# A change to a kernel

A Trainium2 kernel in raw Bass. Each change is traced through the code before it is run; then its result is given, and at the end why.

## The inputs

From the reference program:

~~~python
kernel_name = 'mk_vit_tower_cls_d4_tok_img256_r4_ffa447'
~~~

The reference program's inputs, by name, type and shape:

~~~text
x: float32 [2, 64, 128, 64]
cls_tok: float32 [1, 1, 64]
L0_tok_W: float32 [64, 1152]
L0_attn_x_mix: float32 [6, 64]
L0_attn_W_r: float32 [64, 64]
L0_attn_W_k: float32 [64, 64]
L0_attn_W_v: float32 [64, 64]
L0_attn_W_o: float32 [64, 64]
L0_attn_A_w: float32 [64, 64]
L0_attn_B_w: float32 [64, 64]
L0_attn_b_w: float32 [64]
L0_attn_A_a: float32 [64, 64]
L0_attn_B_a: float32 [64, 64]
L0_attn_b_a: float32 [64]
L0_attn_A_g: float32 [64, 128]
L0_attn_B_g: float32 [128, 64]
L0_attn_k_k: float32 [64]
L0_attn_k_a: float32 [64]
L0_attn_r_k: float32 [64]
L0_attn_gn_w: float32 [64]
L0_attn_gn_b: float32 [64]
L0_ffn_attention_mask: float32 [8, 1, 1, 1024]
L0_ffn_wr: float32 [64, 1]
L0_ffn_br: float32 [1]
L0_ffn_w1: float32 [64, 256]
L0_ffn_b1: float32 [256]
L0_ffn_w2: float32 [256, 64]
L0_ffn_b2: float32 [64]
L1_attn_Wq: float32 [64, 64]
L1_attn_bq: float32 [64]
L1_attn_Wk: float32 [64, 64]
L1_attn_bk: float32 [64]
L1_attn_Wv: float32 [64, 64]
L1_attn_bv: float32 [64]
L1_ffn_ln1_w: float32 [64]
L1_ffn_ln2_w: float32 [64]
L1_ffn_wq: float32 [64, 64]
L1_ffn_wk: float32 [32, 64]
L1_ffn_wv: float32 [32, 64]
L1_ffn_wo: float32 [64, 64]
L1_ffn_router_w: float32 [8, 64]
L1_ffn_w1: float32 [8, 170, 64]
L1_ffn_w2: float32 [8, 64, 170]
L1_ffn_w3: float32 [8, 170, 64]
L2_attn_w_qkv: float32 [192, 64]
L2_attn_w_proj: float32 [64, 64]
L2_attn_qn_w: float32 [2]
L2_attn_kn_w: float32 [2]
L2_ffn_router_w: float32 [32, 64]
L2_ffn_router_b: float32 [32]
L2_ffn_W1: float32 [32, 64, 16]
L2_ffn_b1: float32 [32, 16]
L2_ffn_W2: float32 [32, 16, 64]
L2_ffn_b2: float32 [32, 64]
L3_attn_wq: float32 [512, 65]
L3_attn_wv: float32 [512, 65]
L3_attn_wk: float32 [8, 64]
L3_attn_fanout_w: float32 [64, 65]
L3_attn_a2a: int32 [255]
L3_ffn_gate_w: float32 [64, 8]
L3_ffn_gate_b: float32 [8]
L3_ffn_w1: float32 [8, 64, 256]
L3_ffn_b1: float32 [8, 256]
L3_ffn_w2: float32 [8, 256, 64]
L3_ffn_b2: float32 [8, 64]
~~~

## The kernel

This version passes the check below. Parts that the changes do not touch are left out, as marked.

~~~python
from contextlib import ExitStack
import numpy as np
import concourse.bass as bass
from concourse import mybir
ALU = mybir.AluOpType
ACT = mybir.ActivationFunctionType
F32 = mybir.dt.float32
I32 = mybir.dt.int32
BF16 = mybir.dt.bfloat16
AX = mybir.AxisListType
B = 2
D = 64
# ... lines 13 to 16 left out
PADSEQ = P * NT
# ... lines 18 to 30 left out
        self.eng, self.sem, self.n = eng, sem, 0
# ... lines 32 to 91 left out
    c["c_half"] = np.stack([half == 0, half == 1], 1).astype(np.float32)
    win = np.zeros((128, 47), np.float32)
    win[:64, 15] = 1.0
    win[64:, 31] = 1.0
    c["c_window"] = win
    own, rows = np.zeros((128, OWN), np.float32), np.zeros((OWN, 128), np.float32)
    maxed = np.array([MAXED[4 * (r % 16) + r // 32] for r in range(128)])
    for k in range(3):
        for h in range(2):
            own[64 * h:64 * h + 64, 32 * k + h] = -1.0
            rows[32 * k + h] = maxed & (half == h)
    c["c_own"], c["c_rows"] = own, rows
    ex = np.zeros((64, 8 * 170), np.float32)
    for k in range(24):
        ex[k, (k % 8) * 170:(k % 8 + 1) * 170] = 1.0
    c["c_expand"] = ex
    return c
def bc(ap, n):
    return ap.unsqueeze(1).to_broadcast([ap.shape[0], n, ap.shape[1]])
def bcl(ap, w):
    return ap.unsqueeze(2).to_broadcast([ap.shape[0], ap.shape[1], w])
class Core:
    def __init__(self, nc, A, ctx):
        self.nc, self.A, self.ctx = nc, A, ctx
# ... lines 116 to 121 stand in the diff
        return (ctx or self.ctx).enter_context(self.nc.sbuf_tensor(name, shape, dt))
    def sem(self, name):
        self.sems.append(self.nc.alloc_semaphore(name=name))
        return self.sems[-1]
    def recycle_semaphores(self):
        with self.nc.Block() as block:
            @block.gpsimd
# ... lines 129 to 134 stand in the diff
    for g in range(NG):
        if free is not None:
            free(g)
        for j in range(3):
            ins = nc.tensor.transpose(K.ps[0:cols, g, j * rows:(j + 1) * rows], src(3 * g + j),
                                      K.ident[0:rows, 0:rows])
        ins.then_inc(done, 1)
def pair_transposes(nc, K, x, done):
    for u in range(T // 2):
        ins = nc.tensor.transpose(K.ps[:, u // 3, (u % 3) * P:(u % 3 + 1) * P],
                                  x[:, 2 * u:2 * u + 2, :].rearrange("p a b -> p (a b)"), K.ident[0:P, 0:P])
        if u % 3 == 2:
            ins.then_inc(done, 1)
def layernorm_dve(nc, dve, link, x, out, tmp, st, var_ready, std_ready, eps=1e-5):
    w = x.shape[2]
    link(nc.vector.tensor_reduce(st[:, 0, :], x, AX.X, ALU.add))
    link(nc.vector.tensor_scalar(st[:, 0, :], st[:, 0, :], 1.0 / w, None, ALU.mult))
    link(nc.vector.tensor_tensor(out, x, bcl(st[:, 0, :], w), ALU.subtract))
    link(nc.vector.tensor_tensor(tmp, out, out, ALU.mult))
    link(nc.vector.tensor_reduce(st[:, 1, :], tmp, AX.X, ALU.add))
    nc.vector.tensor_scalar(st[:, 1, :], st[:, 1, :], 1.0 / w, eps, ALU.mult, ALU.add).then_inc(var_ready, 1)
    dve.wait_ge(std_ready, 1)
    link(nc.vector.reciprocal(st[:, 3, :], st[:, 2, :]))
    link(nc.vector.tensor_tensor(out, out, bcl(st[:, 3, :], w), ALU.mult))
def root_act(nc, act, st, var_ready, std_ready, n=1):
    act.wait_ge(var_ready, n)
    nc.scalar.activation(st[:, 2, :], st[:, 1, :], ACT.Sqrt).then_inc(std_ready, 1)
class ProjectionInputs:
    LOADS = 12
    ORDER = ((0, "W_r", 0, 64), (2, "W_k", 64, 64), (3, "W_v", 128, 64), (1, "A_w", 192, 64),
             (4, "A_a", 256, 64), (5, "A_g", 320, 128))
    def __init__(self, K, ctx):
        sb = lambda n, s: K.sb("rf_" + n, s, ctx=ctx)
        self.x2, self.xc, self.tmp = sb("x2", [P, T, 128]), sb("xc", [P, T, 64]), sb("tmp", [P, NT, 64])
        self.st, self.mix = sb("st", [P, 4, T]), sb("mix", [128, 6])
        self.WA, self.BB, self.BG = sb("WA", [128, 512]), sb("BB", [128, 128]), sb("BG", [128, 64])
# ... lines 171 to 177 stand in the diff
        pool.wait_ge(self.nil, 2)
        pool.wait_ge(self.b_in, 48)
    def load(self, nc, sp, A):
        for half in range(2):
            rows = slice(64 * half, 64 * half + 64)
            for _, name, c, n in self.ORDER:
                sp.dma_start(self.WA[rows, c:c + n], A["L0_attn_" + name]).then_inc(self.w_in, 16)
            with nc.allow_non_contiguous_dma(reason="six columns"):
                sp.dma_start(self.mix[rows, :], A["L0_attn_x_mix"].rearrange("i d -> d i")).then_inc(self.mix_in, 16)
        sp.wait_ge(self.nil, 1)
        sp.dma_start(self.BB[0:64, 0:64], A["L0_attn_B_w"]).then_inc(self.b_in, 16)
        sp.dma_start(self.BB[64:128, 64:128], A["L0_attn_B_a"]).then_inc(self.b_in, 16)
        sp.dma_start(self.BG[:], A["L0_attn_B_g"]).then_inc(self.b_in, 16)
    def mixed(self, nc, dve, link):
        dve.wait_ge(self.mix_in, 32)
        link(nc.vector.tensor_scalar(self.mix[0:64, :], self.mix[0:64, :], -1.0, 1.0, ALU.mult, ALU.add))
        dve.wait_ge(self.w_in, 16 * self.LOADS)
        for i, _, c, n in self.ORDER:
            link(nc.vector.tensor_scalar(self.WA[:, c:c + n], self.WA[:, c:c + n], self.mix[:, i:i + 1], None,
                                         ALU.mult))
    def variance(self, nc, link, h, b, var_ready):
        t = slice(NT * b, NT * b + NT)
        x, st = self.xc[:, t], self.st
        link(nc.vector.tensor_reduce(st[:, 0, t], h[:, t], AX.X, ALU.add))
# ... lines 202 to 218 left out
def stage_embed(nc, K, A, R):
    with ExitStack() as ctx:
        sb = lambda n, s: K.sb("em_" + n, s, ctx=ctx)
        sem = lambda n: K.sem("em_" + n)
# ... lines 223 to 227 left out
        XT = sb("XT", [128, COLS])
        w_in, id_in, x_in, pad_ok, cls_in = (sem("w_in"), sem("id_in"), [sem("x_in0"), sem("x_in1")], sem("pad_ok"),
                                             sem("cls_in"))
        wc_ps, wc_sb = sem("wc_ps"), sem("wc_sb")
        emb_ps, emb_sb, tr_ps, edge_ok = sem("emb_ps"), sem("emb_sb"), sem("tr_ps"), sem("edge_ok")
        h_ok, chain, var_ready, std_ready = sem("h_ok"), sem("chain"), sem("var"), sem("std")
        ps = K.ps
        x = A["x"]
        with nc.Block() as block:
            @block.sync
            def _(sp):
                W = A["L0_tok_W"].rearrange("(a g) (s c) -> g s a c", g=4, c=64)
                for g in range(4):
                    for twice in range(2):
                        sp.dma_start(WS[18 * g:18 * g + 18, :, twice], W[g]).then_inc(w_in, 16)
                sp.dma_start(dft[:], A["c_dft"]).then_inc(w_in, 16)
                for b in range(2):
                    sp.dma_start(xs[0:64, b], x[b, :, 0:72, :]).then_inc(x_in[b], 16)
                    sp.dma_start(xs[64:128, b, 0:64], x[b, :, 64:128, :]).then_inc(x_in[b], 16)
                sp.dma_start(K.ident[:], A["c_ident"]).then_inc(id_in, 16)
                sp.dma_start(id2[:], A["c_ident2"]).then_inc(id_in, 16)
                for b in range(2):
                    sp.dma_start(XT[0:64, b * PADSEQ:b * PADSEQ + 1],
                                 A["cls_tok"][0, 0, :].unsqueeze(1)).then_inc(cls_in, 16)
# ... lines 252 to 258 stand in the diff
                    act.wait_ge(wc_ps, i + 1)
                    nc.scalar.copy(Wc[:, :, 32 * i:32 * i + 32].rearrange("p l o -> p o l"),
                                   ps[:, 2 + i, :].rearrange("p (o l) -> p o l", l=16)).then_inc(wc_sb, 1)
                for g in range(NG):
                    act.wait_ge(tr_ps, g + 1)
                    nc.scalar.copy(K.h[:, 3 * g:3 * g + 3, :].rearrange("p a b -> p (a b)"),
                                   ps[0:P, g % 3, 0:192]).then_inc(h_ok, 1)
                    if g == 2:
                        R.root(nc, act, 0, var_ready, std_ready)
            @block.vector
            def _(dve):
                link = Chain(dve, chain)
                for b in range(2):
                    nc.vector.memset(XT[64:128, b * PADSEQ:b * PADSEQ + 1], 0.0)
                    nc.vector.memset(XT[:, b * PADSEQ + SEQ:(b + 1) * PADSEQ], 0.0).then_inc(edge_ok, 1)
                for b in range(2):
                    dve.wait_ge(x_in[b], 32)
                    nc.vector.tensor_copy(xs[64:128, b, 64:72],
                                          xs[64:128, b, 63:64, :].to_broadcast([64, 8, 64])).then_inc(pad_ok, 1)
                for b in range(2):
                    for half in range(2):
                        dve.wait_ge(emb_ps, b + 1)
                        XV = XT[:, b * PADSEQ + 1:b * PADSEQ + SEQ].rearrange("p (v n) -> p v n", n=16)
                        nc.vector.tensor_copy(XV[:, :, 8 * half:8 * half + 8],
                                              ps[:, 4 + 2 * b + half, :].rearrange("p (n v) -> p v n", v=64)
                                              ).then_inc(emb_sb, 1)
                    if b == 0:
                        R.mixed(nc, dve, link)
                        dve.wait_ge(h_ok, 3)
                        R.variance(nc, link, K.h, 0, var_ready)
                    else:
                        link(R.normed(nc, dve, link, 0, std_ready))
# ... lines 291 to 327 left out
def stage_rwkv(nc, K, A):
    outer = ExitStack()
    with outer:
        sb = lambda n, s: K.sb("rw_" + n, s, ctx=outer)
# ... lines 332 to 335 left out
        with ExitStack() as front:
            R = ProjectionInputs(K, front)
            stage_embed(nc, K, A, R)
            rwkv_projections(nc, K, A, TM, pre, R)
# ... lines 340 to 350 left out
def rwkv_projections(nc, K, A, TM, pre, R):
    with ExitStack() as ctx:
        sb = lambda n, s: K.sb("rp_" + n, s, ctx=ctx)
        sem = lambda n: K.sem("rp_" + n)
        ps = K.ps
        WA, BB, BG, S, x2 = R.WA, R.BB, R.BG, R.S, R.x2
# ... lines 357 to 365 left out
        with nc.Block() as block:
# ... lines 367 to 375 left out
            def _(dve):
                link = Chain(dve, chain)
                R.variance(nc, link, K.h, 1, var_ready)
                R.normed(nc, dve, link, 1, std_ready).then_inc(x_ready, 1)
# ... lines 380 to 395 left out
            def _(act):
# ... lines 397 to 400 left out
                R.root(nc, act, 1, var_ready, std_ready)
# ... lines 402 to 454 left out
def rwkv_scaled(nc, K, A, TM, QT, BK, Y, bonus, F, pre):
    with ExitStack() as ctx:
        sb = lambda n, s: K.sb("rs_" + n, s, ctx=ctx)
        sem = lambda n: K.sem("rs_" + n)
        ps, ident = K.ps, K.ident
# ... lines 460 to 480 left out
        with nc.Block() as block:
# ... lines 482 to 522 left out
                act.wait_ge(cum_ps, 3)
                nc.scalar.activation(three(E3), ps[0:P, 3:6, 0:384], ACT.Exp).then_inc(e_ok, 1)
                act.wait_ge(cum_ps, 6)
                nc.scalar.activation(three(E1), ps[0:P, 0:3, 0:384], ACT.Exp).then_inc(e_ok, 1)
                nc.scalar.activation(three(E2), ps[0:P, 0:3, 0:384], ACT.Exp, scale=-1.0).then_inc(e_ok, 1)
                act.wait_ge(scaled, 1)
                nc.scalar.copy(KK2[:, :, 1], KK).then_inc(kk_twice, 1)
                act.wait_ge(scaled, 2)
                nc.scalar.copy(Rt2[:, :, 1], Rt).then_inc(r_twice, 1)
                for t in range(T):
                    act.wait_ge(tr_ps, t + 1)
                    nc.scalar.copy(flat(QT[:, t]), ps[:, t % 4, 0:GRP]).then_inc(tr_sb, 1)
                nc.scalar.activation(Y[:, :, 64:128], KK, ACT.Identity, scale=-1.0)
                act.wait_ge(f_sum, 1)
                nc.scalar.activation(F[:], F[:], ACT.Exp).then_inc(f_ok, 1)
            @block.tensor
            def _(pe):
                pe.wait_ge(c_in, 112)
                pe.wait_ge(gated, 1)
                for m in (1, 0):
                    for q in range(3):
                        nc.tensor.matmul(ps[0:P, 3 * m + q, 0:384], rel[:, m, :], TM[:, 6 * q:6 * q + 6, W_],
                                         start=True, stop=True).then_inc(cum_ps, 1)
                for c in range(NT):
                    for b in range(2):
# ... lines 548 to 553 stand in the diff
                for t in range(T):
                    if t >= 4:
                        pe.wait_ge(tr_sb, t - 3)
                    for j, src in enumerate((KK2, Rt2, BK)):
                        ins = nc.tensor.transpose(ps[:, t % 4, j * P:(j + 1) * P], flat(src[:, t]), ident[0:P, 0:P])
                    ins.then_inc(tr_ps, 1)
def rwkv_chunks(nc, K, A, TM, QT, Bt, Kt, Y, F, O, pre):
    with ExitStack() as ctx:
        sb = lambda n, s: K.sb("rc_" + n, s, ctx=ctx)
        ps, ident = K.ps, K.ident
        sem = lambda n: K.sem("rc_" + n)
        M4 = sb("M4", [P, T, 4, P])
        XF = sb("XF", [P, T, P])
        mask4, half, c_in = pre["mask4"], pre["half"], pre["chunks_in"]
        sub, eye = half[:, 6], half[:, 7]
        by_ps, by_sb = sem("bv_ps"), sem("bv_sb")
        flat = lambda a: a.rearrange("p a b -> p (a b)")
        LOW, HIGH, HB = slice(0, 64), slice(64, P), P - 64
        with ExitStack() as inner:
            si = lambda n, s: K.sb("rc_" + n, s, ctx=inner)
            XC = si("XC", [P, T, 2, 64])
            NL = si("NL", [P, 2, T, 64])
            T1 = si("T1", [P, NT, 2, 64])
            qk_ps, m_ok, xs_ok, x0, nl_ok, pch = (sem("qk_ps"), sem("m_ok"), sem("xs_ok"), sem("x0"), sem("nl"),
                                                  sem("pool_chain"))
# ... lines 579 to 582 left out
            with nc.Block() as block:
                @block.tensor
                def _(pe):
                    for t in range(T):
                        if t >= 4:
                            pe.wait_ge(m_ok, t - 3)
                        bank = 2 * (t % 4)
                        for k in range(2):
                            h = slice(64 * k, 64 * k + 64)
                            nc.tensor.matmul(ps[0:P, bank + k, 0:2 * P], QT[h, t, 2, :], flat(QT[h, t, 0:2, :]),
                                             start=True, stop=True)
                        nc.tensor.matmul(ps[0:P, bank, 2 * P:3 * P], QT[0:64, t, 0, :], QT[0:64, t, 2, :],
# ... lines 595 to 653 left out
                def _(dve):
                    tt = nc.vector.tensor_tensor
                    dve.wait_ge(c_in, 32)
                    for t in range(T):
                        dve.wait_ge(qk_ps, t + 1)
                        bank = 2 * (t % 4)
                        tt(M4[:, t].rearrange("p (a b) c -> p a (b c)", a=2), ps[0:P, bank:bank + 2, 0:2 * P],
                           mask4[:].rearrange("p (a b) c -> p a (b c)", a=2), ALU.mult)
                        tt(XC[LOW, t, 0, :], ps[LOW, bank, 228:292], sub[LOW], ALU.mult)
                        tt(XC[HIGH, t, 0, 0:HB], ps[HIGH, bank, 292:292 + HB], sub[HIGH, 0:HB],
# ... lines 664 to 829 left out
        sb = lambda n, s: K.sb("ro_" + n, s, ctx=ctx)
        sem = lambda n: K.sem("ro_" + n)
        ps = K.ps
# ... lines 833 to 884 left out
class LinearInputs:
    H, LOADS = 8, 14
    def __init__(self, K, ctx):
        sb = lambda n, s: K.sb("li_" + n, s, ctx=ctx)
# ... lines 889 to 892 left out
    def fill(self, nc, pool):
        for k, (a, v) in enumerate(((self.wb[:], 0.0), (self.lone[:], 0.0), (self.WT[:], 0.0), (self.lone[0:1], 1.0))):
            if k:
                pool.wait_ge(self.nil, k)
            nc.gpsimd.memset(a, v).then_inc(self.nil, 1)
# ... lines 898 to 908 left out
        I = LinearInputs(K, ctx)
        depths(nc, K, A, I)
        linear_attention(nc, K, A, I)
def depths(nc, K, A, I):
# ... lines 913 to 916 left out
    with ExitStack() as ctx:
        sb = lambda n, s: K.sb("md_" + n, s, ctx=ctx)
        sem = lambda n: K.sem("md_" + n)
        ps = K.ps
# ... lines 921 to 923 left out
        before = sb("before", [P, P])
# ... lines 925 to 941 left out
        with nc.Block() as block:
# ... lines 943 to 956 left out
            def _(pool):
                nc.gpsimd.memset(ones[:], 1.0).then_inc(ones_ok, 1)
                I.fill(nc, pool)
# ... lines 960 to 1029 left out
            def _(pe):
# ... lines 1031 to 1055 left out
                        ins = nc.tensor.matmul(ps[:, HID_BANK[n] + h, 0:GRP], w1[r, m * 128:m * 128 + 128],
                                               XT[r, g * GRP:(g + 1) * GRP], start=True, stop=True)
                    ins.then_inc(hid_ps, 1)
                for g in range(3):
                    pe.wait_ge(hid_sb, max(4, 2 * g + 2))
                    for k in range(2):
                        for h in range(2):
                            ins = nc.tensor.matmul(ps[64 * h:64 * h + 64, 2 + g, 0:GRP], w2[:, k],
                                                   HT[:, k, h, g * GRP:(g + 1) * GRP], start=k == 0, stop=k == 1,
                                                   skip_group_check=True)
                    ins.then_inc(y_ps, 1)
                for u in range(PAIRS):
                    if u % 3 == 0:
                        pe.wait_ge(y_sb, u // 3 + 1)
                    ins = nc.tensor.transpose(ps[0:P, 5 + u // 3, (u % 3) * 128:(u % 3 + 1) * 128],
                                              YT[:, u * P:(u + 1) * P], K.ident[:])
                    if u % 3 == 2:
                        ins.then_inc(back_ps, 1)
                pe.wait_ge(ones_ok, 1)
                for t in range(T):
                    b, j = t // NT, t % NT
                    if j == 0:
                        pe.wait_ge(pool_ok, POOLED * (b + 1))
                    for i in range(POOLED):
# ... lines 1080 to 1085 stand in the diff
    PART = (slice(0, EARLY), slice(EARLY, NT))
    with ExitStack() as ctx:
        sb = lambda n, s: K.sb("la_" + n, s, ctx=ctx)
        sem = lambda n: K.sem("la_" + n)
        ps = K.ps
        xn, tmp, st = sb("xn", [P, T, 64]), sb("tmp", [P, T, 64]), sb("st", [P, 4, T])
        x2 = sb("x2", [P, NT, B, 64])
        Win, WT, wb, lone, bmask, fold = I.Win, I.WT, I.wb, I.lone, I.bmask, I.fold
        XT = sb("XT", [128, PADSEQ])
        XE = sb("XE", [128, 128])
        q = sb("q", [128, NT, 128])
        k = sb("k", [128, H, 128])
        v1 = sb("v1", [128, H, 129])
        edge = sb("edge", [128, 2, 128])
        qs = sb("qs", [128, 3, NT * H])
        kmT = sb("kmT", [128, H])
        ones8 = sb("ones8", [H, 128])
        gm, ke, ee, e2 = sb("gm", [H, 16]), sb("ke", [H, 16]), sb("ee", [H, 16]), sb("e2", [H, 2, 128])
        ve = sb("ve", [H, 17])
        D, L = sb("D", [H, 128]), sb("L", [H, 128])
        G, R = sb("G", [128, H, 128]), sb("R", [128, H, 17])
        rsum = sb("rsum", [128, 1])
        cx = sb("cx", [128, B, H, 8])
        blk = sb("blk", [P, NT, 128])
# ... lines 1110 to 1113 left out
        ones_ok, xe_ok, q_ps, q_sb, e_ps, e_sb = (sem("ones_ok"), sem("xe_ok"), sem("q_ps"), sem("q_sb"),
                                                  sem("e_ps"), sem("e_sb"))
# ... lines 1116 to 1127 left out
        with nc.Block() as block:
# ... lines 1129 to 1156 left out
            def _(dve):
# ... lines 1158 to 1180 left out
                for a in range(2):
                    dve.wait_ge(q_sb, (1, 3)[a])
# ... lines 1183 to 1191 left out
                dve.wait_ge(e_sb, 1)
# ... lines 1193 to 1216 left out
                for i in range(3):
# ... lines 1218 to 1222 left out
                    nc.vector.tensor_copy(R[:, s, 16], gram[:, :, 128])
                    nc.vector.tensor_reduce(R[:, s, 0:16], G[:, s].rearrange("p g (h x) -> p g x h", x=16), AX.X,
# ... lines 1225 to 1239 left out
            def _(act):
# ... lines 1241 to 1249 left out
                for i in range(2):
                    act.wait_ge(q_ps, i + 1)
                    nc.scalar.copy(q[:, 4 * i:4 * i + 4].rearrange("p i c -> p (i c)"), ps[:, 6 + i, :]).then_inc(q_sb, 1)
                act.wait_ge(e_ps, 1)
                nc.scalar.copy(q[:, 8], ps[:, 0, 0:128]).then_inc(q_sb, 1)
                nc.scalar.copy(edge[:].rearrange("p a c -> p (a c)"), ps[:, 0, 128:384]).then_inc(e_sb, 1)
# ... lines 1256 to 1275 left out
            def _(pe):
# ... lines 1277 to 1282 left out
                def bias_q(bank):
                    nc.tensor.matmul(ps[:, bank, :].rearrange("p (i c) -> p i c", i=4), lone[:], bc(wb[:, 0], 4),
                                     start=True, stop=False, skip_group_check=True)
                def bias_kv(bank):
                    nc.tensor.matmul(ps[:, bank, :].rearrange("p (g c) -> p g c", g=2), lone[:],
                                     bc(wb[:, 1:3].rearrange("p a c -> p (a c)"), 2), start=True, stop=False,
                                     skip_group_check=True)
                for bank in (6, 7):
                    bias_q(bank)
                for bank in (1, 2):
                    bias_kv(bank)
# ... lines 1294 to 1305 left out
                                           skip_group_check=True)
                    if i % 4 == 3:
                        ins.then_inc(q_ps, 1)
                nc.tensor.matmul(ps[:, 0, 0:384], lone[:], wb[:].rearrange("p a c -> p (a c)"), start=True, stop=False,
                                 skip_group_check=True)
                pe.wait_ge(xe_ok, 1)
                nc.tensor.matmul(ps[:, 0, 0:384], XE[:], WT[:].rearrange("p a c -> p (a c)"), start=False, stop=True,
                                 skip_group_check=True).then_inc(e_ps, 1)
                bias_kv(4)
                for g in range(H):
                    o = ps[:, 1 + g // 2, (g % 2) * 256:(g % 2) * 256 + 256].rearrange("p (a c) -> p a c", a=2)
                    for late, h0, h1 in ((0, g, H), (1, 0, g)):
                        if h1 > h0:
                            c0 = 128 * g + late
                            ins = nc.tensor.matmul(o[:, :, 16 * h0:16 * h1], XT[:, c0:c0 + 128],
                                                   WT[:, 1:3, 16 * h0:16 * h1], start=False, stop=True,
                                                   skip_group_check=True)
                    if g % 2:
                        ins.then_inc(kv_ps, 1)
                for g in range(H):
                    if g % 2 == 0:
                        pe.wait_ge(k_sb, g // 2 + 1)
                    if g == 4:
                        pe.wait_ge(q_sb, 1)
# ... lines 1330 to 1340 stand in the diff
                    if g == 0:
                        pe.wait_ge(v_sb, 4)
                    ins = nc.tensor.matmul(ps[:, 1 + g // 3, (g % 3) * 129:(g % 3) * 129 + 129], k[:, g], v1[:, g],
                                           start=True, stop=True)
                    if g in (2, 5, 7):
                        ins.then_inc(gr_ps, 1)
                pe.wait_ge(l_ok, 1)
                nc.tensor.matmul(ps[:, 4, 0:17], L[:], ve[:], start=True, stop=False)
                for g in range(H):
                    if g % 3 == 0:
                        pe.wait_ge(r_ok, g // 3 + 1)
                    ins = nc.tensor.matmul(ps[:, 4, 0:17], fold[:, 112 - 16 * g:240 - 16 * g], R[:, g],
                                           start=False, stop=(g == H - 1))
                ins.then_inc(cx_ps, 1)
                pe.wait_ge(loaded, 16 * H)
                pe.wait_ge(e_sb, 1)
                for i in range(NT):
                    ins = nc.tensor.transpose(ps[:, QT_BANKS[i // 3], (i % 3) * P:(i % 3 + 1) * P], blk[:, i],
                                              K.ident[0:P, 0:P])
                    if i % 3 == 2:
                        ins.then_inc(qt_ps, 1)
                pe.wait_ge(cx_ok, B)
                for g in range(3):
                    pe.wait_ge(qt_sb, g + 1)
# ... lines 1365 to 1422 left out
def gqa_prepare(nc, K, A, x2, Q6, QT, KT, V1, WoT, W):
    with ExitStack() as ctx:
        sb = lambda n, s, dt=F32: K.sb("ga_" + n, s, dt, ctx=ctx)
        sem = lambda n: K.sem("ga_" + n)
        ps = K.ps
# ... lines 1428 to 1441 left out
        qkv_ps, qkv_sb, z_ok, q6_ok, k6_ok, t_ps, t_act, t_dve = (
            sem("qkv_ps"), sem("qkv_sb"), sem("zeros"), sem("q6_ok"), sem("k6_ok"), sem("t_ps"), sem("t_act"),
# ... lines 1444 to 1446 left out
        with nc.Block() as block:
# ... lines 1448 to 1487 left out
            def _(dve):
# ... lines 1489 to 1501 left out
                dve.wait_ge(qkv_sb, T // 2)
# ... lines 1503 to 1528 left out
            def _(act):
# ... lines 1530 to 1540 left out
                for u in range(T // 2):
                    act.wait_ge(qkv_ps, u + 1)
                    nc.scalar.copy(qkv[:, 2 * u:2 * u + 2].rearrange("p a b -> p (a b)"),
                                   ps[0:P, 3 + u % 4, 0:256]).then_inc(qkv_sb, 1)
# ... lines 1545 to 1551 left out
            def _(pe):
# ... lines 1553 to 1559 left out
                for u in range(T // 2):
                    pe.wait_ge(tr_sb, u // 3 + 1)
                    if u >= 4:
                        pe.wait_ge(qkv_sb, u - 3)
                    nc.tensor.matmul(ps[0:P, 3 + u % 4, 0:256], XT[:, u // 3, (u % 3) * P:(u % 3 + 1) * P],
                                     WT[:].rearrange("p k o -> p (k o)"), start=True, stop=True).then_inc(qkv_ps, 1)
                pe.wait_ge(qkv_sb, T // 2)
# ... lines 1567 to 1577 left out
def gqa_maxima(nc, K, A, Q6, QT, KT, W):
    NH = 4
    with ExitStack() as ctx:
        sb = lambda n, s, dt=F32: K.sb("gm_" + n, s, dt, ctx=ctx)
        sem = lambda n: K.sem("gm_" + n)
        ps = K.ps
# ... lines 1584 to 1602 left out
        with nc.Block() as block:
# ... lines 1604 to 1639 left out
            def _(act):
                act.wait_ge(W.rows_in, 64)
                for m in range(WSTEPS):
                    bank = 6 + m % 2
                    act.wait_ge(W.turned, m + 1)
                    if m < 3:
                        w = min(512, W.HID - 512 * m)
                        ins = nc.scalar.activation(W.w13[:, 512 * m:512 * m + w], ps[:, bank, 0:w], ACT.Copy,
                                                   scale=W.lnc[:, 0:1])
                    elif m == 3:
                        ins = nc.scalar.copy(W.w2T[:, 0:8].rearrange("p a b -> p (a b)"), ps[:, bank, :])
                    else:
                        nc.scalar.copy(W.w2T[:, 8:10].rearrange("p a b -> p (a b)"), ps[:, bank, 0:128])
                        nc.scalar.copy(W.w2T[0:W.rows[-1], 10], ps[0:W.rows[-1], bank, 128:192])
                        ins = nc.scalar.activation(W.rT[:], ps[:, bank, 192:200], ACT.Copy, scale=W.lnc[:, 0:1])
# ... lines 1655 to 1661 left out
            def _(pe):
                def turn_weights(m):
                    bank = 6 + m % 2
# ... lines 1665 to 1668 left out
                    if m < 3:
                        for k in range(4):
                            c = 4 * m + k
                            if c < W.NCH:
                                r = W.rows[c]
                                ins = nc.tensor.transpose(ps[:, bank, 128 * k:128 * k + r], W.win[0:r, c],
                                                          K.ident[0:r, 0:r])
                    else:
                        for c in range(8) if m == 3 else range(8, W.NCH):
                            r = W.rows[c]
                            ins = nc.tensor.transpose(ps[0:r, bank, 64 * (c % 8):64 * (c % 8) + 64],
                                                      W.w2in[:, 128 * c:128 * c + r], K.ident[0:64, 0:64])
                        if m == 4:
                            ins = nc.tensor.transpose(ps[:, bank, 192:200], W.rin[:].rearrange("p a b -> p (a b)"),
# ... lines 1683 to 1707 left out
def gqa_attend(nc, K, A, QT, KT, V1, WoT, x2):
# ... lines 1709 to 1719 left out
    with ExitStack() as ctx:
        sb = lambda n, s, dt=F32: K.sb("gt_" + n, s, dt, ctx=ctx)
        sem = lambda n: K.sem("gt_" + n)
        ps = K.ps
# ... lines 1724 to 1731 left out
        with nc.Block() as block:
            @block.gpsimd
            def _(pool):
                for n, (b, c, j, hp) in enumerate(units):
                    if j >= 3 * c:
                        pool.wait_ge(exp_ok, n + 1)
                        d = PT[:, n % 4, :, 0:P]
                        nc.gpsimd.affine_select(out=d, in_=d, compare_op=ALU.is_ge, fill=0.0, base=0,
# ... lines 1740 to 1826 left out
def moe_top2(nc, K, A, x2, W):
    NE, HID, NCH, rows = W.NE, W.HID, W.NCH, W.rows
    KW = 64
    with ExitStack() as ctx:
        sb = lambda n, s, dt=F32: K.sb("mt_" + n, s, dt, ctx=ctx)
        sem = lambda n: K.sem("mt_" + n)
        ps = K.ps
# ... lines 1834 to 1845 left out
        H = sb("H", [128, 4, GRP])
# ... lines 1847 to 2023 left out
        sb = lambda n, s, dt=F32: K.sb("pa_" + n, s, dt, ctx=ctx)
# ... lines 2025 to 2034 left out
def pairs_prepare(nc, K, A, Q12, K12, V1, qk, wpT):
    with ExitStack() as ctx:
        sb = lambda n, s, dt=F32: K.sb("pp_" + n, s, dt, ctx=ctx)
        sem = lambda n: K.sem("pp_" + n)
        ps = K.ps
# ... lines 2040 to 2052 left out
        qkv_ps, qkv_sb, ones_ok, zero_ok, m_ok, r_ok = (sem("qkv_ps"), sem("qkv_sb"), sem("ones"), sem("zeros"),
                                                        sem("m_ok"), sem("r_ok"))
        hi_ok, rest_ok, mid_ok = sem("hi_ok"), sem("rest_ok"), sem("mid_ok")
# ... lines 2056 to 2059 left out
        with nc.Block() as block:
# ... lines 2061 to 2071 left out
            def _(dve):
# ... lines 2073 to 2077 left out
                def means(c):
                    t, n = GROUPS[c]
                    g = slice(t, t + n)
                    dve.wait_ge(qkv_sb, 3 * c + 3)
# ... lines 2082 to 2085 left out
                def scale(c):
# ... lines 2087 to 2099 left out
                    nc.vector.tensor_copy(slot(K12, t, n, 0), half(qk, t, n, 64)).then_inc(hi_ok, 1)
                    dve.wait_ge(hi_ok, c + 1)
# ... lines 2102 to 2119 left out
            def _(act):
# ... lines 2121 to 2140 left out
                for u in range(9):
# ... lines 2142 to 2145 left out
                    nc.scalar.copy(qk[:, 2 * u:2 * u + 2, :], both[:, :, 0:128]).then_inc(qkv_sb, 1)
# ... lines 2147 to 2154 left out
                    nc.scalar.copy(slot(K12, t, n, 1), half(sq, t, n, 64)).then_inc(mid_ok, 1)
                    nc.scalar.copy(slot(Q12, t, n, 3), half(sq, t, n, 0))
                    nc.scalar.copy(slot(K12, t, n, 3), half(sq, t, n, 64))
                    for k in (1, 4):
                        nc.scalar.copy(slot(Q12, t, n, k), slot(Q12, t, n, 0))
                    for k in (2, 5):
                        nc.scalar.copy(slot(K12, t, n, k), slot(K12, t, n, 0))
            @block.tensor
            def _(pe):
                pe.wait_ge(c_in, 64)
                for i in range(3):
                    nc.tensor.transpose(ps[0:64, 7, 64 * i:64 * i + 64], W3[:, i], K.ident[0:64, 0:64])
                nc.tensor.transpose(ps[0:64, 7, 192:256], wp[:], K.ident[0:64, 0:64]).then_inc(wt_ps, 1)
                pe.wait_ge(x_ok, 1)
                transposes(nc, K, lambda t: xn[:, t], P, 64, tr_ps)
                pe.wait_ge(wt_sb, 2)
                for u in range(9):
                    if u < 8:
                        pe.wait_ge(tr_sb, ((u // 4) * PADSEQ + 256 * (u % 4) + 255) // GRP + 1)
                    else:
                        pe.wait_ge(last_sb, 1)
                        pe.wait_ge(qkv_sb, 1)
                    for i in range(2):
                        c0 = (u // 4) * PADSEQ + (2 * (u % 4) + i) * 128
# ... lines 2179 to 2184 stand in the diff
    steps = [[(0, 0, 0, 0, 512)],
             [(0, 1, 0, 128, 384), (0, 3, 384, 384, 128)],
             [(0, 2, 0, 256, 256), (1, 6, 256, 256, 256)]]
    steps += [[(1, j, 0, 0, 512)] for j in range(5)]
    steps += [[(1, 5, 0, 128, 384), (1, 7, 384, 384, 128)]]
    per = len(steps)
    diag = {0: (0,), 1: (0, 384), 2: (0, 256), 7: (0,), 8: (0, 384)}
    RING = 4
    N = BH * per
    TURNS = {0: ("q", 0), 1: ("q", 1), 2: ("k", 0), 3: ("k", 1), 4: ("y", 0), 5: ("y", 1), 6: ("y", 2)}
    YTILES = ((0, 3), (3, 6), (6, 8))
    LAST_STEP = 4 * per + 8
    def turns_at(n):
        bh, s = n // per, n % per
        found = []
        if s in TURNS:
            which, i = TURNS[s]
            owner = bh - 1 if which == "y" else bh + 1
            if 0 <= owner < BH:
                found.append((owner, which, i))
        if n == LAST_STEP:
            found.append((0, "last", 0))
        return found
    FIRST = [(0, which, i) for which in "qk" for i in range(2)]
# ... lines 2209 to 2212 left out
    with ExitStack() as ctx:
        sb = lambda n, s, dt=F32: K.sb("pt_" + n, s, dt, ctx=ctx)
        sem = lambda n: K.sem("pt_" + n)
        ps = K.ps
# ... lines 2217 to 2230 left out
        with nc.Block() as block:
# ... lines 2232 to 2235 left out
            def _(dve):
# ... lines 2237 to 2281 left out
                for n in range(N + per):
# ... lines 2283 to 2292 left out
                    if n < N and s in diag:
                        dve.wait_ge(exp_ok, 2 * n + 2)
                        for c0 in diag[s]:
                            d = PT[:, n % RING, :, c0:c0 + 128]
# ... lines 2297 to 2387 left out
def pairs_project(nc, K, A, Yt, YL, wpT):
    with ExitStack() as ctx:
        sb = lambda n, s, dt=F32: K.sb("po_" + n, s, dt, ctx=ctx)
        sem = lambda n: K.sem("po_" + n)
        ps = K.ps
# ... lines 2393 to 2395 left out
        with nc.Block() as block:
            @block.tensor
            def _(pe):
# ... lines 2399 to 2408 left out
                for g in range(NG):
                    pe.wait_ge(yt_sb, (1, 2, 2, 3, 4, 4)[g])
                    for j in range(3):
                        c0 = (3 * g + j) * P
                        ins = nc.tensor.matmul(ps[0:P, (5 + g) % 8, j * 64:(j + 1) * 64], flat[:, c0:c0 + P], wpT[:],
# ... lines 2414 to 2429 left out
def stage_switch(nc, K, A, D):
# ... lines 2431 to 2436 left out
    with ExitStack() as ctx:
        sb = lambda n, s, dt=F32: K.sb("sw_" + n, s, dt, ctx=ctx)
        sem = lambda n: K.sem("sw_" + n)
        ps = K.ps
# ... lines 2441 to 2447 left out
        H, OT = sb("H", [128, RING, GRP]), sb("OT", [128, 2, GRP])
# ... lines 2449 to 2456 left out
        with nc.Block() as block:
# ... lines 2458 to 2472 left out
            def _(pool):
# ... lines 2474 to 2482 left out
                D.fill(nc, pool)
# ... lines 2484 to 2549 left out
                    act.wait_ge(dn_ps, (g + 1) * NCH)
                    act.wait_ge(bk_ok, g) if g else None
                    nc.scalar.copy(OT[:, g % 2], ps[:, 4 + g % 2, 0:GRP]).then_inc(dn_sb, 1)
                for g in range(NG):
                    for c in range(0, NCH, 2):
                        n = g * NCH + c
                        act.wait_ge(up_ps, n + 1)
                        if n >= RING:
                            act.wait_ge(dn_ps, n - RING + 1)
                        nc.scalar.activation(H[:, n % RING], ps[:, n % 4, 0:GRP], ACT.Relu).then_inc(re_act, 1)
                    if g:
                        out(g - 1)
                out(NG - 1)
                D.evict(nc, act, ps)
            @block.tensor
            def _(pe):
                transposes(nc, K, lambda t: K.h[:, t], P, 64, tr_ps)
                pe.wait_ge(r_ok, 1)
                nc.tensor.transpose(ps[0:64, 6, 0:E], rin[:], K.ident[0:E, 0:E]).then_inc(rw_ps, 1)
                pe.wait_ge(rw_sb, 1)
                for p in range(PARTS):
                    pe.wait_ge(tr_sb, NG if p == 2 else 2 * p + 2)
                    for i in range(SIX):
                        t = SIX * p + i
                        ins = nc.tensor.matmul(ps[0:P, LBANK[p], i * E:(i + 1) * E], XT[0:64, t * P:(t + 1) * P], rwT[:],
# ... lines 2575 to 2580 stand in the diff
                                                  K.ident[0:P, 0:P])
                    ins.then_inc(xo_ps, 1)
                pe.wait_ge(w1_ok, 1)
                def down(n):
                    g, c = n // NCH, n % NCH
                    pe.wait_ge(re_dve if n % 2 else re_act, n // 2 + 1)
                    if c == 0:
                        pe.wait_ge(xo_sb, NG)
                    if c == 0 and g >= 2:
                        pe.wait_ge(dn_sb, g - 1)
                    o = ps[64 * (c % 2):64 * (c % 2) + 64, 4 + g % 2, 0:GRP]
                    if c == 0:
                        nc.tensor.matmul(o, b2[:], XT[:, g * GRP:(g + 1) * GRP], start=True, stop=False)
                    nc.tensor.matmul(o, W2[:, c], H[:, n % RING], start=(c == 1), stop=(c >= NCH - 2)).then_inc(dn_ps, 1)
                def turn(g):
                    pe.wait_ge(dn_sb, g + 1)
                    if g >= 2:
                        pe.wait_ge(bk_ok, g - 1)
                    for j in range(3):
                        ins = nc.tensor.matmul(ps[0:P, 6 + g % 2, 64 * j:64 * j + 64],
                                               OT[:, g % 2, j * P:(j + 1) * P], eye2[:], start=True, stop=True)
                    ins.then_inc(bk_ps, 1)
                for n in range(N + 2):
                    if n < N:
                        g, c = n // NCH, n % NCH
# ... lines 2606 to 2618 left out
class CapacityInputs:
    E, FF, HALF, PARTS_ = 8, 256, 4, 3
    def __init__(self, nc, K, ctx):
        sb = lambda n, s, dt=F32: K.sb("ci_" + n, s, dt, ctx=ctx)
# ... lines 2623 to 2660 left out
    def fill(self, nc, pool):
        nc.gpsimd.memset(self.zero[:], 0.0).then_inc(self.zero_ok, 1)
        pool.wait_ge(self.zero_ok, 1)
        nc.gpsimd.memset(self.onesP[:], 1.0).then_inc(self.filled, 1)
        for k, v in enumerate((1e4, -1e4, 0.0)):
            pool.wait_ge(self.filled, k + 1)
            nc.gpsimd.memset(self.cst[:, k], v).then_inc(self.filled, 1)
def stage_capacity(nc, K, A, C):
# ... lines 2669 to 2673 left out
    with ExitStack() as ctx:
        sb = lambda n, s, dt=F32: K.sb("cp_" + n, s, dt, ctx=ctx)
        sem = lambda n: K.sem("cp_" + n)
        ps = K.ps
# ... lines 2678 to 2685 left out
        H = sb("H", [128, 2 * HALF, 2, SLOTS])
# ... lines 2687 to 2979 left out
class DistanceInputs:
    def __init__(self, K, ctx):
        sb = lambda n, s, dt=F32: K.sb("dw_" + n, s, dt, ctx=ctx)
# ... lines 2983 to 3020 left out
    def fill(self, nc, pool):
        nc.gpsimd.memset(self.af[:], -1.0).then_inc(self.filled, 1)
        pool.wait_ge(self.filled, 1)
        nc.gpsimd.memset(self.cf[:], -1.0).then_inc(self.filled, 1)
        pool.wait_ge(self.filled, 2)
        nc.gpsimd.memset(self.XD[64:65], 1.0).then_inc(self.filled, 1)
        pool.wait_ge(self.filled, 3)
        nc.gpsimd.memset(self.XD[64:65, :, 3, 111:128:16], 0.0).then_inc(self.filled, 1)
        pool.wait_ge(self.filled, 4)
        nc.gpsimd.memset(self.f2[:], 0.0).then_inc(self.filled, 1)
        pool.wait_ge(self.filled, 5)
        nc.gpsimd.memset(self.lone[:], 1.0).then_inc(self.filled, 1)
        pool.wait_ge(self.filled, 6)
        pool.wait_ge(self.in_, 16 * self.LOADS)
        nc.gpsimd.tensor_copy(self.half8[:].rearrange("p (a h) -> p a h", h=2), bc(self.half[:], 4)
                              ).then_inc(self.filled, 1)
        pool.wait_ge(self.filled, 7)
        nc.gpsimd.tensor_copy(self.rows[:], self.rows32[:]).then_inc(self.filled, 1)
        for b in range(B):
            pool.wait_ge(self.filled, 8 + b)
            nc.gpsimd.tensor_copy(self.VR[:, b, :, :, 64], bc(self.half8[:], 4)).then_inc(self.filled, 1)
# ... lines 3042 to 3093 left out
        sb = lambda n, s, dt=F32: K.sb("ds_" + n, s, dt, ctx=ctx)
# ... lines 3095 to 3099 left out
def distance_attend(nc, K, A, D, xn, rstd, acc):
# ... lines 3101 to 3121 left out
    with ExitStack() as ctx:
        sb = lambda n, s, dt=F32: K.sb("da_" + n, s, dt, ctx=ctx)
        sem = lambda n: K.sem("da_" + n)
        ps = K.ps
# ... lines 3126 to 3136 left out
        g_ps, xg_ok, t_ps, x_ok, nx_ok, q_ps, q_sb = (sem("g_ps"), sem("xg_ok"), sem("t_ps"), sem("x_ok"),
                                                      sem("nx_ok"), sem("q_ps"), sem("q_sb"))
# ... lines 3139 to 3143 left out
        pairs_of = lambda bank: ps[:, bank, :].rearrange("p (a t) -> p a t", a=2)
        with nc.Block() as block:
            @block.vector
            def _(dve):
                link = Chain(dve, chain)
                tt = nc.vector.tensor_tensor
                def query(b, hp, o):
                    nc.vector.tensor_scalar(QH[:, b, hp], o, D.wrec[:, hp:hp + 1], D.bq[:, hp:hp + 1], ALU.mult,
                                            ALU.add).then_inc(q_sb, 1)
# ... lines 3153 to 3211 left out
                dve.wait_ge(q_sb, 4)
                for j, (b, s) in enumerate(units):
                    n = step_of[j]
                    if by[j] == "D":
                        if made["D"][j] == made["D"][half0]:
                            dve.wait_ge(q_sb, 8)
# ... lines 3218 to 3235 left out
            def _(act):
# ... lines 3237 to 3249 left out
                act.wait_ge(q_sb, 4)
# ... lines 3251 to 3253 left out
                for j, (b, s) in enumerate(units):
                    n = step_of[j]
                    if j == half0:
                        act.wait_ge(q_sb, 8)
# ... lines 3258 to 3291 left out
            def _(pe):
# ... lines 3293 to 3304 left out
                def extra(x):
                    kind, j = EXTRAS[x][0], int(EXTRAS[x][1])
                    if x < 2:
                        pe.wait_ge(q_sb, 4)
                    elif EXTRAS[x - 2][0] == "Q":
                        pe.wait_ge(q_sb, 4 + 2 * int(EXTRAS[x - 2][1]) + 2)
                    elif EXTRAS[x - 2][0] == "S":
                        pe.wait_ge(s_sb, int(EXTRAS[x - 2][1]) + 1)
                    else:
                        pe.wait_ge(v_sb, int(EXTRAS[x - 2][1]) + 1)
                    if kind == "Q":
                        for a in range(2):
                            hp = 2 * j + a
                            ins = nc.tensor.matmul(pairs_of(2 + x % 2)[:, a], D.WqT[0:64, 128 * hp:128 * hp + 128],
                                                   XG[0:64, 1], start=True, stop=True)
                    elif kind == "S":
                        if j == 0:
                            pe.wait_ge(D.scaled, 4)
                        for a in range(2):
                            hp = 2 * (j % 2) + a
                            ins = nc.tensor.matmul(pairs_of(2 + x % 2)[0:OWN, a], D.own[:, hp], QH[:, j // 2, hp],
                                                   start=True, stop=True)
                    else:
                        pe.wait_ge(xd_ok, 2)
                        ins = nc.tensor.matmul(ps[:, 2 + x % 2, :], D.XD[:, j // 4, j % 4], D.WvT[:],
                                               start=True, stop=True)
                    ins.then_inc(x_ps, 1)
                pe.wait_ge(D.selected, NT + 2)
                for c in range(2):
                    for i in range(NT):
# ... lines 3335 to 3346 stand in the diff
                    ins = nc.tensor.matmul(pairs_of(2 + hp // 2)[:, hp % 2], D.WqT[0:64, 128 * hp:128 * hp + 128],
                                           XG[0:64, 0], start=True, stop=True)
                    if hp % 2:
                        ins.then_inc(q_ps, 1)
                pe.wait_ge(D.scaled, 4)
                pe.wait_ge(q_sb, 4)
                for n, (b, k, m) in enumerate(steps):
                    e = 4 * b + k
                    if m == 0 and e >= 2:
                        pe.wait_ge(exp_ok, e - 1)
                    if m == 0:
                        if e == 0:
                            pe.wait_ge(nil_ok, 1)
                        else:
                            pe.wait_ge(own_ok, b + 1)
                        offsets(e, True)
                    pe.wait_ge(ad_dve, made["D"][first[n + 1]])
                    pe.wait_ge(ad_act, made["A"][first[n + 1]])
                    for hp in range(4):
                        for j in range(first[n], first[n + 1]):
                            q = j - first[n]
                            o = ps[32 * q:32 * q + 32, 4 * (e % 2) + hp // 2, SELP * (hp % 2):SELP * (hp % 2) + SELP]
                            ins = nc.tensor.matmul(o, D.win[:, int(by[j] == "D"), hp, 15 - m:47 - m], AD[:, j % RING, hp],
                                                   start=False, stop=False, skip_group_check=True)
                    if n == 22:
# ... lines 3372 to 3376 left out
                    if n in WEIGH:
                        hp = WEIGH[n]
                        if hp == 0:
                            pe.wait_ge(exp_ok, 4)
                            pe.wait_ge(v_sb, 8)
                            pe.wait_ge(q_sb, 8)
# ... lines 3383 to 3397 left out
def distance_output(nc, K, A, xn, rstd, D, acc, C):
    with ExitStack() as ctx:
        sb = lambda n, s, dt=F32: K.sb("dq_" + n, s, dt, ctx=ctx)
        sem = lambda n: K.sem("dq_" + n)
        ps = K.ps
# ... lines 3403 to 3409 left out
        with nc.Block() as block:
            @block.gpsimd
            def _(pool):
                C.fill(nc, pool)
# ... lines 3414 to 3468 left out
        K = Core(nc, A, ctx)
# ... lines 3470 to 3497 left out
~~~

## The check

Each version is built for the chip and then run in the instruction-level simulator with its race detector on. The run must end, and the outputs must be finite and agree with the reference within bounds. A version can fail by a data race, a semaphore race, a deadlock, NaN or inf, wrong values, a read of memory that it has not written, or a refusal by the build. The simulator fills memory that was never written with NaN and refuses most reads of bytes that still belong to an earlier tile.

## Change 1, to the kernel above

~~~diff
--- before.py
+++ after.py
@@ -116,6 +116,7 @@
         self.ps = ctx.enter_context(nc.psum_tensor("ps", [128, 8, 512], F32))
         self.h = self.sb("h", [P, T, D])
         self.ident = self.sb("ident", [128, 128])
+        self.idle = self.sb("idle", [128, 512], BF16)
         self.written = nc.alloc_semaphore(name="out_written")
         self.sems = []
     def sb(self, name, shape, dt=F32, ctx=None):
@@ -129,6 +130,9 @@
             def _(pool):
                 self.nc.clear_and_free_semaphores(self.sems)
         self.sems = []
+def unread(nc, K, bank, n, c0=0):
+    for _ in range(n):
+        nc.tensor.matmul(K.ps[:, bank, c0:512], K.idle[:, 0:128], K.idle[:, c0:512], start=True, stop=True)
 def row(ap, n):
     return ap.unsqueeze(0).to_broadcast([n, ap.shape[0]])
 def transposes(nc, K, src, rows, cols, done, free=None):
@@ -171,7 +175,10 @@
         self.S = sb("S", [128, 2, PADSEQ + 1])
         self.w_in, self.mix_in, self.b_in, self.nil = (K.sem("rf_w_in"), K.sem("rf_mix_in"), K.sem("rf_b_in"),
                                                        K.sem("rf_nil"))
-    def fill(self, nc, pool):
+        self.idle_ok = K.sem("rf_idle")
+    def fill(self, nc, pool, idle):
+        nc.gpsimd.memset(idle, 1.0).then_inc(self.idle_ok, 1)
+        pool.wait_ge(self.idle_ok, 1)
         nc.gpsimd.memset(self.BB[:], 0.0).then_inc(self.nil, 1)
         pool.wait_ge(self.nil, 1)
         nc.gpsimd.memset(self.S[64:128, :, 0:1], 0.0).then_inc(self.nil, 1)
@@ -252,7 +259,7 @@
                 R.load(nc, sp, A)
             @block.gpsimd
             def _(pool):
-                R.fill(nc, pool)
+                R.fill(nc, pool, K.idle[:])
             @block.scalar
             def _(act):
                 for i in range(2):
@@ -548,6 +555,7 @@
                         ins = nc.tensor.matmul(ps[64 * b:64 * b + 64, 6, 2 * c:2 * c + 2], TM[:, b * NT + c, W_],
                                                sums[:], start=True, stop=True)
                 ins.then_inc(lm_ps, 1)
+                unread(nc, K, 7, 32)
                 pe.wait_ge(kk_twice, 1)
                 pe.wait_ge(r_twice, 1)
                 pe.wait_ge(scaled, 4)
@@ -1080,6 +1088,7 @@
                         ins = nc.tensor.matmul(ps[0:P, 1, t:t + 1], mask[:, b * POOLED + i, j * P:(j + 1) * P], ones[:],
                                                start=i == 0, stop=i == POOLED - 1)
                 ins.then_inc(sum_ps, 1)
+                unread(nc, K, 4, 10)
 def linear_attention(nc, K, A, I):
     H = I.H
     EARLY = 4
@@ -1330,11 +1339,14 @@
                     ins = nc.tensor.transpose(ps[:, 5 + g // 4, (g % 4) * 128:(g % 4) * 128 + 128], k[:, g], K.ident[:])
                     if g % 4 == 3:
                         ins.then_inc(kt_ps, 1)
+                pe.wait_ge(q_sb, 2)
+                unread(nc, K, 7, 12)
                 pe.wait_ge(km_ok, 2)
-                pe.wait_ge(q_sb, 2)
                 nc.tensor.transpose(ps[0:H, 7, 0:128], kmT[:], K.ident[:]).then_inc(km_ps, 1)
+                unread(nc, K, 7, 5, 256)
                 pe.wait_ge(d_ok, 1)
                 nc.tensor.matmul(ps[:, 7, 128:256], ones8[:], D[:], start=True, stop=True).then_inc(mb_ps, 1)
+                unread(nc, K, 7, 10, 256)
                 for g in range(H):
                     if g % 4 == 0:
                         pe.wait_ge(ke_ok, g // 4 + 1)
@@ -2179,6 +2191,9 @@
                         ins = nc.tensor.matmul(ps[:, (6 + u) % 8, 192 * i:192 * i + 192],
                                                XT[:, c0:c0 + 128] if u < 8 else XL[:, i], WT[:], start=True, stop=True)
                     ins.then_inc(qkv_ps, 1)
+                pe.wait_ge(qkv_sb, 9)
+                pe.wait_ge(hi_ok, 2)
+                unread(nc, K, 7, 24)
 def pairs_attend(nc, K, A, Q12, K12, V1, qk, Yt, YL):
     SCALE = float(np.float32(1.0 / np.sqrt(2)))
     BH = 16
@@ -2575,6 +2590,8 @@
                                                start=True, stop=True)
                     ins.then_inc(lg_ps, 1)
                 for g in range(NG):
+                    if g % 2 == 0 and g:
+                        unread(nc, K, g, 5)
                     pe.wait_ge(one_ok, g // 2 + 1)
                     for i in range(3):
                         ins = nc.tensor.transpose(ps[0:XR, g, i * P:(i + 1) * P], xo[:, 3 * g + i, :],
@@ -3335,12 +3352,14 @@
                         ins = nc.tensor.matmul(ps[:, 2 + c, 0:128], D.Sel[:, i, 128 * c:128 * c + 128],
                                                K.h[:, i:T:NT, :], start=(i == 0), stop=(i == NT - 1))
                 ins.then_inc(g_ps, 1)
+                unread(nc, K, 0, 14)
                 pe.wait_ge(xg_ok, 1)
                 for c in range(2):
                     for b in range(B):
                         ins = nc.tensor.transpose(ps[:, 6, SELP * b + 128 * c:SELP * b + 128 * c + 128],
                                                   xg2[:, B * c + b].rearrange("p i d -> p (i d)"), K.ident[:])
                 ins.then_inc(t_ps, 1)
+                unread(nc, K, 0, 5)
                 pe.wait_ge(x_ok, 1)
                 pe.wait_ge(D.w_sb, 5)
                 for hp in range(4):
~~~

### Trace

1. Hunks, in order.
- Core: new bf16 SBUF tensor `idle` [128, 512], 1 KiB per partition.
- `unread`: n matmuls, `idle[:, 0:128]` by `idle[:, c0:512]`, into `ps[:, bank, c0:512]`, `start=True`, no increment.
- `fill`: new semaphore `rf_idle`, GpSimd memset of `idle`; the caller in `stage_embed` passes `K.idle[:]`.
- `rwkv_scaled`: 32 into bank 7.
- `depths`: 10 into bank 4.
- `linear_attention`: `q_sb >= 2` moves above `km_ok`; 12 into all of bank 7, then 5 and 10 into columns 256:512.
- `pairs_prepare`: waits `qkv_sb >= 9`, `hi_ok >= 2`, then 24 into bank 7.
- `stage_switch`: 5 into bank 2 (g=2), 5 into bank 4 (g=4).
- `distance_attend`: 14 and 5 into bank 0.

2. Legality and first write. Both operands are bf16 in SBUF; the output is fp32, 512 or 256 columns, one bank at most. `idle` is written by the memset in the `stage_embed` block, which GpSimd itself waits on (`pool.wait_ge(self.idle_ok, 1)`). The first read is in `rwkv_scaled`, two blocks later. PE never waits on `idle_ok`; the order comes from block boundaries, the same mechanism that carries `K.ident` and `WA` to later stages. Each written value is 128.0, finite. The one extra semaphore is freed with `K.sems`. No SBUF total can be formed.

3. `rwkv_scaled`. PE writes banks 0 to 5 (`3 * m + q`), bank 6 (`lm_ps`), then `t % 4`. ACT reads 0:3, 3:6 and `t % 4`. Bank 7 is in no printed line of this block. The DVE part is left out.

4. `depths`, bank 4. `ps[.., 2 + g, 0:GRP]` at g=2 is bank 4, so it has a reader. PE then executes `pe.wait_ge(y_sb, u // 3 + 1)`; the transposes fill banks `5 + u // 3`, one per g, so at u=6 the wait is `y_sb >= 3`. That count covers the third evacuation into `YT`, which is bank 4, and it precedes `unread`. The lines incrementing `y_sb` are left out; the printed wait fits one increment per g.

5. `linear_attention`, first call. `q_sb` is incremented by the ACT copies of bank 6 (value 1), bank 7 (value 2), then bank 0 (value 3). All come from one engine in that order, so `q_sb >= 2` means the copy of `ps[:, 7, :]` has completed. The `k` transposes use `5 + g // 4`, banks 5 and 6. Moving the wait earlier cannot block: it needs `q_ps` 2, issued long before. The 12 dummies precede the `kmT` transpose on PE; the Trainium skill, TensorE: Matmul & The Clock Gate, states that matmuls start and complete in program order, so the transpose result lands last in columns 0:128.

6. `linear_attention`, second call. The sequence on PE is now:
- `transpose(ps[0:H, 7, 0:128], kmT[:], ...).then_inc(km_ps, 1)`
- `unread(nc, K, 7, 5, 256)`: five writes to `ps[0:128, 7, 256:512]`
- `pe.wait_ge(d_ok, 1)`

Who reads `ps[0:8, 7, 0:128]`? PE cannot read PSUM and GpSimd has no port, so ACT or DVE does, released by `km_ps`. That line is left out, but the increment exists only to release such a reader. When `km_ps` reaches 1, PE is starting the first dummy, with no wait between the increment and the five matmuls, and the dummies increment nothing. The reader therefore cannot be ordered after them, and they are not ordered after the reader, since `d_ok` comes later. The reader touches partitions 0 to 7, quadrant 0 of bank 7; the dummies write all four quadrants of bank 7.

7. Do the disjoint columns (0:128 against 256:512) save it? The Trainium skill, PSUM — Partial Sum Buffer, says two engines on one bank and quadrant collide even at different addresses, and that guarding is by bank and quadrant. The bytes are disjoint, so the data itself is safe: `start=True` clears bits only, and the transpose is finished. What remains is an unordered PE write and ACT/DVE read in one bank and quadrant, which is a bank conflict by the hardware rule.

8. How does the kernel treat shared banks elsewhere in this block? The original matmul into `ps[:, 7, 128:256]` is held by `d_ok`, which follows the `km_ps` reader through `D`. Bank 0 is read in two parts by ACT alone, after `e_ps`. The gram matmuls increment `gr_ps` at g = 2, 5, 7, exactly when banks 1, 2, 3 are complete. Every printed case keeps PE out of a bank being read; the new lines break this pattern.

9. Third call. `matmul(ps[:, 7, 128:256], ones8, D).then_inc(mb_ps, 1)` is followed directly by ten writes to `ps[:, 7, 256:512]`. The reader released by `mb_ps` reads bank 7, all quadrants, with nothing ordering it against these ten. This repeats the conflict of step 6. Written-bits do no harm: the `mb` matmul has `start=True, stop=True` and nothing accumulates onto it.

10. `pairs_prepare`. Bank `(6 + u) % 8`: u=0 is 6, u=1 is 7, u=8 is 6. `qkv_sb >= 9` covers all nine `qk` copies. The copy carrying the increment reads `both[:, :, 0:128]`; the read of columns 128:192 sits in left-out lines. Only u=1 uses bank 7, and seven later increments follow on ACT. The weights in bank 7 were evacuated by `wt_sb >= 2`. `hi_ok` comes from DVE, which depends on `qkv_sb` and not on later PE work, so no cycle is visible.

11. `stage_switch`. Banks 2 and 4 are overwritten by the `xo` transposes right afterwards, but the dummies stand before `one_ok`. Earlier readers: the `tr_ps` evacuations, closed by `tr_sb >= NG` at p=2. The logits sit in `LBANK[p]`, whose values are left out. If they include 2 or 4, the reader is ordered by `one_ok` 1 (before g=2) or 2 (before g=4) only; this cannot be settled from the printed lines.

12. `distance_attend`. Printed PE writes before the steps loop use banks 2, 3 and 6. Among the printed lines of the steps loop, bank 0 is first used at `4 * (e % 2) + hp // 2`, after `offsets(e, True)`, whose body is left out. Should it not restart the group, 128.0 would leak in; the argument `True` suggests a start, unconfirmed.

13. Weighing. The build looks legal, `idle` is written before use, and no wait forms a cycle. The unordered pair of step 6 exists on every schedule, as does that of step 9; the doubts in steps 11 and 12 come later and are only possible. The accesses share a bank but no bytes, so a pass remains possible if the detector compares bytes alone. The forecast is a PSUM bank conflict on bank 7 in `linear_attention`, between `unread(nc, K, 7, 5, 256)` and the reader of `km_ps`.

Verdict before the run: it fails with a data race (chance of passing: 35 in 100).

### Result

The version failed with a data race.

~~~text
PsumBankConflict: PSUM bank conflict (core 0): DVE READ(ps) and the earlier PE WRITE(ps) both use PSUM bank 7, partitions 0-31, and nothing orders them: the earlier instruction is PE instruction #1316 and engine DVE is only synchronized with PE instructions through #1311.
Prior Instruction I-3247 :  PE Matmult out=[dt.float32@ps_set+3840:[[4096, 128], [1, 256]]] in=[dt.bfloat16@idle_set+256:[[512, 128], [1, 256]], dt.bfloat16@idle_set:[[512, 128], [1, 128]]] start_tensor_calc=True stop_tensor_calc=True tile_size=(128, 128) tile_position=(0, 0) 
Current Instruction I-3065 : DVE TensorReduce wait:S[la_km_ps]>=1 out=[dt.float32@la_gm_set:[[16, 8], [1, 16]]] in=[dt.float32@ps_set+3584:[[4096, 8], [1, 16], [16, 8]]] op=AluOpType.max axis=AxisListType.X  update:S[la_chain]++1
~~~

## Trying a fix

Step 6 found this fault. PE #1316 is the last of the five bank-7 dummies (offset 3840, column 256). The DVE TensorReduce (offset 3584, column 0), released by `la_km_ps`, is ordered only through #1311, the `kmT` transpose. Step 9 found the same slip after `mb_ps`.

~~~diff
--- before.py
+++ after.py
@@ -1344,8 +1344,9 @@
                 pe.wait_ge(km_ok, 2)
                 nc.tensor.transpose(ps[0:H, 7, 0:128], kmT[:], K.ident[:]).then_inc(km_ps, 1)
-                unread(nc, K, 7, 5, 256)
+                pe.wait_ge(e_sb, 1)
+                unread(nc, K, 0, 5, 256)
                 pe.wait_ge(d_ok, 1)
                 nc.tensor.matmul(ps[:, 7, 128:256], ones8[:], D[:], start=True, stop=True).then_inc(mb_ps, 1)
-                unread(nc, K, 7, 10, 256)
+                unread(nc, K, 0, 10, 256)
                 for g in range(H):
                     if g % 4 == 0:
~~~

Both dummy groups leave the bank that the `km_ps` and `mb_ps` readers use. Bank 0's printed reads are ACT copies closed by `e_sb`, and ACT needs no later PE work for that count, so no cycle is visible. No printed PE line uses bank 0 again before the `blk` transposes. Left-out readers, the `LBANK` values in `stage_switch` and the `v` reads in `pairs_prepare` remain risks that the first fault may have hidden, but a pass is likelier. Chance of passing: 82 in 100.

The patched version passed the check.

The run confirms that the patched version passes in the simulator; it was not run on a chip. The patch cures the fault: the five and ten matmuls stay, now in bank 0, at the cost of one added wait on `e_sb`. It gives up no printed part of the change. Moving the ten after `mb_ps` is not proven necessary, as no run tested that hunk alone. That bank 0 is free there rests partly on left-out lines.

## Why change 1 failed

The rule comes from the Trainium skill, PSUM — Partial Sum Buffer: two engines must be kept apart by bank and quadrant, even at disjoint columns. Before the change, PE's next write to the bank of the `kmT` transpose stood behind `d_ok`, which likely follows the `km_ps` reader through `D`.

On a chip, overlap raises `PSUM_COLLISION`, status 1004, and the read can return wrong data.

The trace in hindsight. Steps 6 and 7 decided it, judged by bank and quadrant. One clause of step 7 goes too far: "the data itself is safe" holds only for the bytes stored in the bank, since on a chip the colliding read can return wrong data even at disjoint columns.

The message names the reader that step 6 inferred from left-out lines, and settles step 13's doubt: the detector flags a shared bank with disjoint bytes. The second conflict, of step 9, was never reported by a run, and the patched version no longer has it. Steps 3, 4, 10, 11 and 12 rested partly on left-out lines, step 8 inferred the link from `d_ok` to the reader, and step 9 inferred the reader of `mb_ps`, whose line is left out. The patched version keeps the calls of steps 3, 4, 10, 11 and 12 unchanged, so their doubts close in the simulator only.

To carry over. When matmuls are added after an increment that releases a PSUM reader, check which bank and quadrants they write, not only which columns. Each quadrant of the bank that they write must have its earlier readers already waited for, or closed by a block boundary, and its next reader not yet released; another quadrant of the same bank may be in use.
